# A change to a kernel

A Trainium2 kernel in raw Bass. Each change is traced through the code before it is run; then its result is given, and at the end why.

## The inputs

From the reference program:

~~~python
kernel_name = 'mk_decoder_preln_d4_seqx_r8_82c281'
~~~

The reference program's inputs, by name, type and shape:

~~~text
x: float32 [16, 128, 128]
ctx_1024: float32 [16, 77, 128]
itok_BxS2_0_2047: int32 [16, 77]
mask_SxS2_ff0: float32 [128, 77]
mask_BxS2_bf0: bool [16, 77]
L0_attn_ln1_g: float32 [128]
L0_attn_ln1_b: float32 [128]
L0_attn_ln2_g: float32 [128]
L0_attn_ln2_b: float32 [128]
L0_attn_W1: float32 [128, 512]
L0_attn_b1: float32 [512]
L0_attn_W2: float32 [512, 128]
L0_attn_b2: float32 [128]
L0_xattn_Wq: float32 [128, 128]
L0_xattn_bq: float32 [128]
L0_xattn_Wk: float32 [128, 128]
L0_xattn_bk: float32 [128]
L0_xattn_Wv: float32 [128, 128]
L0_xattn_bv: float32 [128]
L0_xattn_Wout: float32 [128, 128]
L0_xattn_bout: float32 [128]
L0_ffn_router_w: float32 [128, 8]
L0_ffn_router_b: float32 [8]
L0_ffn_w1: float32 [8, 128, 1024]
L0_ffn_b1: float32 [8, 1024]
L0_ffn_w2: float32 [8, 512, 128]
L0_ffn_b2: float32 [8, 128]
L1_attn_Wq: float32 [128, 128]
L1_attn_bq: float32 [128]
L1_attn_Wk: float32 [128, 128]
L1_attn_bk: float32 [128]
L1_attn_Wv: float32 [128, 128]
L1_attn_bv: float32 [128]
L1_attn_Wo: float32 [128, 128]
L1_attn_bo: float32 [128]
L1_xattn_Wq: float32 [128, 128]
L1_xattn_bq: float32 [128]
L1_xattn_Wk: float32 [128, 128]
L1_xattn_bk: float32 [128]
L1_xattn_Wv: float32 [128, 128]
L1_xattn_bv: float32 [128]
L1_xattn_Wo: float32 [128, 128]
L1_xattn_bo: float32 [128]
L1_ffn_qweights: int32 [6, 128, 128]
L1_ffn_scales: float32 [6, 128, 8]
L1_ffn_biases: float32 [6, 128]
L1_ffn_lora_a: float32 [6, 32, 128]
L1_ffn_lora_b: float32 [6, 128, 32]
L1_ffn_ln_gamma: float32 [3, 128]
L1_ffn_ln_beta: float32 [3, 128]
L2_attn_Wq: float32 [128, 128]
L2_attn_bq: float32 [128]
L2_attn_Wk: float32 [128, 128]
L2_attn_bk: float32 [128]
L2_attn_Wv: float32 [128, 128]
L2_attn_bv: float32 [128]
L2_attn_Wo: float32 [128, 128]
L2_attn_bo: float32 [128]
L2_attn_sample_idx: int32 [35]
L2_xattn_ln_gamma: float32 [128]
L2_xattn_ln_beta: float32 [128]
L2_xattn_w_q: float32 [128, 1024]
L2_xattn_w_kv: float32 [128, 2048]
L2_xattn_w_out: float32 [1024, 128]
L2_xattn_b_out: float32 [128]
L2_xattn_gate: float32 [1]
L2_ffn_U1: float32 [128, 32]
L2_ffn_V1: float32 [32, 512]
L2_ffn_b1: float32 [512]
L2_ffn_U2: float32 [512, 32]
L2_ffn_V2: float32 [32, 128]
L2_ffn_b2: float32 [128]
L3_attn_w_qkv: float32 [384, 128]
L3_attn_w_out: float32 [128, 128]
L3_xattn_Wk: float32 [128, 128]
L3_xattn_Wv: float32 [128, 128]
L3_xattn_bv: float32 [128]
L3_xattn_Wq: float32 [128, 128]
L3_xattn_bq: float32 [128]
L3_xattn_Wo: float32 [128, 128]
L3_xattn_bo: float32 [128]
L3_ffn_wg: float32 [8, 128]
L3_ffn_w1: float32 [8, 256, 128]
L3_ffn_w3: float32 [8, 256, 128]
L3_ffn_w2: float32 [8, 128, 256]
~~~

## The kernel

This version passes the check below. Parts that the changes do not touch are left out, as marked.

~~~python
from contextlib import ExitStack
import numpy as np
import concourse.bass as bass
from concourse import mybir
F32 = mybir.dt.float32
BF16 = mybir.dt.bfloat16
I32 = mybir.dt.int32
U8 = mybir.dt.uint8
ALU = mybir.AluOpType
ACT = mybir.ActivationFunctionType
AX = mybir.AxisListType
NB, S, D = 16, 128, 128
SC = 77
H, DH = 16, 8
U = 4
UA = 2
GA = UA * S
NG = NB // U
GT = U * S
WINDOW = 32
# ... lines 21 to 23 left out
NSAMP = 35
# ... lines 25 to 42 left out
WAT, WSPAN, _at = {}, {}, 0
for _block, _parts in WIDTHS:
    if _block == "L3_ffn":
        WHBM, WCOLS = _at + sum(n for _, n in _parts), _at
# ... lines 47 to 51 left out
    WSPAN[_block] = (_first, _at)
assert WSPAN["L3_ffn"][1] <= WSPAN["L0_ffn"][1]
COLS = [("L0a_g1", 1), ("L0a_b1", 1), ("L0a_fb", 4), ("L0x_bq", 1), ("L0x_bk", 1), ("L0x_bv", 1),
# ... lines 55 to 63 left out
    at, out = 0, {}
# ... lines 65 to 68 left out
CAT, NCOLS = offsets(COLS)
RAT, NROWS = offsets(ROWS)
KAT, NCONST = offsets(CONSTS)
NORM = dict(xg_ready=1, stats=U, moments=U, vareps=1, rstd=1, xn_ready=U, xnT_psum=1, xnT_ready=1)
HEADS = dict(xg_ready=1, stats=UA, moments=UA, vareps=1, rstd=1, xn_ready=UA, xnT_psum=1, xnT_ready=1,
             k_ready=4, v_ready=1, s_psum=8, s_max=8, s_sub=8, p_ready=8, pt_psum=8, pt_ready=8, o_psum=8,
             o_recip=UA, o_ready=UA, x_done=1)
QKV = dict(q_psum=1, q_ready=1, k_psum=1, v_psum=1, oT_psum=1, oT_ready=1, y_psum=1)
# ... lines 77 to 79 left out
def merged(*parts):
    out = {}
    for p in parts:
        for k, v in p.items():
            out[k] = out.get(k, 0) + v
    return out
LN = dict(stats=U, moments=U, vareps=1, rstd=1, xn_ready=U)
LNT = dict(xnT_psum=1, xnT_ready=1)
# ... lines 88 to 98 stand in the diff
                                      m_step=3, mT_psum=1, top=9, sel_psum=1, sel_ready=2, x_done=1)),
    "L2_attn": merged(HEADS, QKV, dict(vm_psum=1, vm_ready=1, o_mix=2 * UA)),
    "L2_xattn": merged(NORM, LN, dict(ctx_ready=1, q_psum=8, q_ready=8, k_psum=8, k_ready=8, v_psum=8,
                                           v_ready=8, s_psum=16, s_max=16, s_sub=16, p_ready=16, s_sum=16,
                                           s_rec=16, s_nrm=16, pt_psum=16, pt_ready=16, o_psum=16,
                                           oT_ready=16, y_psum=1, x_done=1)),
    "L2_ffn": merged(NORM, dict(q_psum=1, q_ready=1, f_psum=4, f_ready=4, o_psum=1, oT_ready=1, y_psum=1,
                                x_done=1)),
    "L3_attn": merged(NORM, PROJ, dict(q_psum=1, q_ready=1, k_psum=2, v_ready=2, elu_min=3, elu_exp=3, k_ready=2,
                                       s_psum=U, kv_ready=2 * U, o_psum=U, o_recip=2 * U, o_ready=U)),
    "L3_xattn": merged(NORM, PROJ, dict(ctx_ready=1, q_psum=1, q_ready=1, k_psum=1, k_ready=1, v_psum=1,
                                        v_ready=1, s_psum=1, s_max=1, s_sub=1, p_ready=1, s_sum=1, s_rec=1,
# ... lines 111 to 116 left out
NAMES = sorted({k for d in PER.values() for k in d})
BASE, _sum = {}, {n: 0 for n in NAMES}
_sum["x_done"] = 4
for _b in BLOCKS:
    BASE[_b] = dict(_sum)
    for _k, _v in PER[_b].items():
        _sum[_k] += GROUPS[_b] * _v
def build(nc, io):
    with ExitStack() as ctx:
        def sb(name, shape, dt=F32):
            return ctx.enter_context(nc.sbuf_tensor(name, shape, dt))
        def psum(name, shape, dt=F32):
# ... lines 129 to 134 stand in the diff
        setup_g = ctx.enter_context(nc.semaphore("setup_g"))
        setup_a = ctx.enter_context(nc.semaphore("setup_a"))
        lora_psum = ctx.enter_context(nc.semaphore("lora_psum"))
        passed_v = ctx.enter_context(nc.semaphore("passed_v"))
        passed_t = ctx.enter_context(nc.semaphore("passed_t"))
        stored = ctx.enter_context(nc.semaphore("stored"))
# ... lines 141 to 148 left out
        w_all = sb("w_all", [128, WCOLS])
        consts = sb("consts", [128, NCONST])
        cols = sb("cols", [128, NCOLS])
        rows = sb("rows", [1, NROWS])
        x = sb("x", [128, NB * D])
        ctxT = sb("ctxT", [128, NB * SC])
        ones = sb("ones", [128, 128])
        mean_w = sb("mean_w", [128, 128])
        neghalf = sb("neghalf", [128, U])
        window_bf = sb("window_bf", [128, S], BF16)
# ... lines 159 to 165 stand in the diff
        pad_u8 = pad_words[:, :].bitcast(U8)
        cmask = sb("cmask", [128, NB * SC])
        idx_i = sb("idx_i", [128, NSAMP], I32)
        idx_f = sb("idx_f", [128, 2, NSAMP])
        onehot = sb("onehot", [128, NSAMP])
        wt = sb("wt", [128, 768])
# ... lines 172 to 181 left out
        kTr = sb("kTr", [128, GT])
        kTx = sb("kTx", [128, U, 4, S])
        vx = sb("vx", [128, U, H, DH + 1])
# ... lines 185 to 192 stand in the diff
        on = sb("on", [128, GT])
        oT = sb("oT", [128, GT])
        on2, oT2 = on[:, 0:GA], oT[:, 0:GA]
        ctxg = sb("ctxg", [128, U * SC])
        ctxa = ctxg[:, :].rearrange("p (a k) -> p a k", a=2)
        xna, xnTa, qTa = [t[:, :].rearrange("p (a k) -> p a k", a=2) for t in (xn, xnT, qT)]
# ... lines 199 to 204 stand in the diff
        rm = sb("rm", [128, 6, U])
        xsT = sb("xsT", [128, U * NSAMP])
# ... lines 207 to 217 left out
        hold = w_all[:, WAT["L2x_wkv"][0]:WAT["L2x_wkv"][0] + NB * D]
        assert 8 * GT + 8 * U * SC <= 7168 and a0 + 7168 + U * 1024 <= WSPAN["L0_ffn"][1]
        ps = psum("ps", [128, 8, 512])
        psS = [ps[:, 0:2, :], ps[:, 2:4, :]]
        psT = ps[:, 4:6, :]
        psA, psB = ps[:, 6, :], ps[:, 7, :]
        bankS, bankT, bankM = [ps[:, 0, :], ps[:, 1, :]], [ps[:, 2, :], ps[:, 3, :]], [ps[:, 6, :], ps[:, 7, :]]
        bankO = [ps[:, 4, :], ps[:, 5, :]]
        def w(name, a=0, b=None):
            at, n = WAT[name]
            return w_all[:, at + a:at + (n if b is None else b)]
        def col(name, i=0):
            return cols[:, CAT[name][0] + i:CAT[name][0] + i + 1]
# ... lines 231 to 233 left out
        def const(name):
            at, n = KAT[name]
            return consts[:, at:at + n]
        ident, bdiag, bdiag16 = const("ident"), const("bdiag"), const("bdiag16")
        heads4, rank, part = const("heads4"), const("rank"), const("part")
        ones_row = ones[0:1, 0:128]
# ... lines 240 to 253 stand in the diff
            sp.dma_start(g2b[:, 1, :], io["ln2_b"].partition_broadcast(128)).then_inc(small_in, 16)
            sp.dma_start(gate[:, 0:1], io["gate"].partition_broadcast(128)).then_inc(small_in, 16)
# ... lines 256 to 263 stand in the diff
            a, z = WSPAN["L2_xattn"]
            sp.dma_start(w_all[:, a:z], io["w"][:, a:z]).then_inc(loaded["L2_xattn"], 16)
            sp.wait_ge(sem["x_done"], BASE["L2_ffn"]["x_done"])
            a, z = WSPAN["L3_ffn"]
            sp.dma_start(w_all[:, a:z], io["w"][:, WCOLS:WHBM]).then_inc(loaded["L3_ffn"], 16)
            sp.wait_ge(sem["x_done"], _sum["x_done"])
            sp.dma_start(io["out"], x[:, :]).then_inc(stored, 16)
            sp.wait_ge(stored, 16)
        def norm_dve(dve, at, r, src, dst, after=None):
# ... lines 273 to 285 left out
                                        ALU.subtract, ALU.mult).then_inc(sem["xn_ready"], 1)
# ... lines 287 to 308 left out
            nc.scalar.copy(dst[:, :], psA[:, :]).then_inc(sem["xnT_ready"], 1)
# ... lines 310 to 339 left out
        def turn_pe(pe, c, at, t):
            pe.wait_ge(*at("p_ready", t + 1))
            if at.has(t - 1):
                pe.wait_ge(*at("pt_ready", t - 1))
            for j in range(4):
# ... lines 345 to 376 stand in the diff
            else:
                keys = xt
# ... lines 379 to 391 stand in the diff
            ins.then_inc(sem["v_psum"], 1)
        def mean_next_pe(pe, c, nxt, o):
            pe.wait_ge(*nxt("v_ready", 1))
            pe.wait_ge(*nxt("q_ready", 1))
            for u in range(UA):
                ins = nc.tensor.matmul(bankM[0][:, u * 128:(u + 1) * 128], mean_w[:, :],
                                       vx[:, UA * o + u, :, 0:DH], start=True, stop=True)
# ... lines 399 to 404 stand in the diff
        def out_pe(pe, c, prev):
            pe.wait_ge(*prev("oT_ready", 1))
            for u in range(UA):
                dst = bankO[1][:, u * S:(u + 1) * S]
                nc.tensor.matmul(dst, oT2[:, u * S:(u + 1) * S], w(c.pre + "_wo"), start=True, stop=False)
                ins = nc.tensor.matmul(dst, ones_row, row(c.pre + "_bo"), start=False, stop=True)
# ... lines 411 to 470 stand in the diff
            mx = smx[:, t % 2, 0:4]
            dve.wait_ge(*cur("s_psum", t + 1))
            if c.mask:
                m = cmask[:, bass.ts(cur.g * UA + u, SC)].unsqueeze(1).broadcast_to([128, 4, SC])
                nc.vector.tensor_tensor(sv, sv, m, ALU.add).then_inc(sem["s_mask"], 1)
                dve.wait_ge(*cur("s_mask", t + 1))
            nc.vector.tensor_reduce(mx, sv, AX.X, ALU.max).then_inc(sem["s_max"], 1)
            dve.wait_ge(*cur("s_max", t + 1))
            if cur.has(t - 3):
                dve.wait_ge(*cur("pt_psum", t - 3))
            nc.vector.tensor_tensor(p4[:, t % 4, 0:4 * c.nk].rearrange("p (j k) -> p j k", j=4), sv,
                                    mx.unsqueeze(2).broadcast_to([128, 4, c.nk]),
                                    ALU.subtract).then_inc(sem["s_sub"], 1)
        def finish_dve(dve, c, at, u):
            dve.wait_ge(*at("o_psum", 4 * u + 4))
            ov = bankO[u][:, 0:H * (DH + 1)].rearrange("p (h e) -> p h e", h=H)
            nc.vector.reciprocal(rec[:, u, :], ov[:, :, DH]).then_inc(sem["o_recip"], 1)
            dve.wait_ge(*at("o_recip", u + 1))
            dv = on2[:, u * S:(u + 1) * S]
            dh = dv.rearrange("p (h e) -> p h e", h=H)
            rb = rec[:, u, :].unsqueeze(2).broadcast_to([128, H, DH])
            if c.kind == "top":
                nc.vector.tensor_tensor(rec[:, u, :], rec[:, u, :], sel_all[:, 0, bass.ts(at.g * UA + u, H)],
                                        ALU.mult).then_inc(sem["o_mix"], 1)
                dve.wait_ge(*at("o_mix", 2 * u + 1))
                nc.vector.tensor_tensor(dh, ov[:, :, 0:DH], rb, ALU.mult).then_inc(sem["o_mix"], 1)
                dve.wait_ge(*at("o_mix", 2 * u + 2))
                nc.vector.tensor_tensor(dv, dv, vmean[at.par][:, u * S:(u + 1) * S],
                                        ALU.add).then_inc(sem["o_ready"], 1)
            else:
                nc.vector.tensor_tensor(dh, ov[:, :, 0:DH], rb, ALU.mult).then_inc(sem["o_ready"], 1)
        def load_next_dve(dve, c, nxt, cur):
# ... lines 503 to 507 left out
            nc.vector.tensor_copy(xg[:, 0:GA], x[:, bass.ts(nxt.g, GA)]).then_inc(sem["xg_ready"], 1)
# ... lines 509 to 511 left out
            dve.wait_ge(*nxt("stats", UA))
# ... lines 513 to 515 left out
            dve.wait_ge(*nxt("moments", UA))
            nc.vector.tensor_scalar(ve[:, 0:UA], mv[:, 0:UA, 1], EPS, None, ALU.add).then_inc(sem["vareps"], 1)
        def norm_next_dve(dve, c, nxt, o):
            dve.wait_ge(*nxt("rstd", 1))
# ... lines 520 to 564 stand in the diff
                                    bankM[0][:, 0:GA].rearrange("p (n e) -> p n e", e=DH),
                                    sel_all[:, 1, bass.ts(nxt.g, UA * H)].unsqueeze(2).broadcast_to([128, UA * H, DH]),
                                    ALU.mult).then_inc(sem["vm_ready"], 1)
        def group_dve(dve, c, cur, prev, nxt, par):
# ... lines 569 to 596 stand in the diff
                    if nxt.has(-1, per=1):
                        pool.wait_ge(*nxt("v_psum", -1))
                    nc.gpsimd.tensor_copy(ctxa[:, 1 - par, :],
# ... lines 600 to 605 stand in the diff
                return Counts(block_name, g, par)
            body(eng, c, None, None, counts(0, 0), 1)
            body(eng, c, counts(0, 0), None, counts(1, 1), 0)
            with eng.Fori(0, (n - 2) // 2) as i:
                for k in range(2):
                    par = (1 + k) % 2
                    body(eng, c, counts(2 * i + (k + 1), par), counts(2 * i + k, 1 - par),
                         counts(2 * i + (k + 2), 1 - par), par)
# ... lines 614 to 619 stand in the diff
            "L1_attn": Heads("L1a", S, kind="rope"),
            "L1_xattn": Heads("L1x", SC, kind="cross"),
            "L2_attn": Heads("L2a", S, kind="top"),
# ... lines 623 to 626 left out
        def project_pe(pe, at, wo, bo):
            pe.wait_ge(*at("o_ready", U))
# ... lines 629 to 632 left out
        def rows_pe(pe, at, lhs, wo, bo, ready, dst=psA):
# ... lines 634 to 642 left out
                nc.scalar.copy(oT[:, :], psB[:, :]).then_inc(sem["oT_ready"], 1)
            else:
                nc.scalar.activation(oT[:, :], psB[:, :], ACT.Identity, bias=bv).then_inc(sem["oT_ready"], 1)
        def residual_dve(dve, at, g, k=1, bank=psA):
            dve.wait_ge(*at("y_psum", k))
            nc.vector.tensor_tensor(x[:, bass.ts(g, GT)], xg[:, :], bank[:, :], ALU.add).then_inc(sem["x_done"], 1)
# ... lines 649 to 674 left out
            nc.vector.tensor_copy(on[:, :], hold[:, bass.ts(g, GT)]).then_inc(sem["hold_ready"], 1)
# ... lines 676 to 682 left out
            nc.vector.tensor_tensor(v3, v3, gain, ALU.mult).then_inc(sem["x_done"], 1)
            dve.wait_ge(*at("x_done", 1))
            nc.vector.tensor_tensor(v3, v3, shift, ALU.add).then_inc(sem["x_done"], 1)
            dve.wait_ge(*at("x_done", 2))
            nc.vector.tensor_tensor(x[:, bass.ts(g, GT)], xg[:, :], xn[:, :], ALU.add).then_inc(sem["x_done"], 1)
# ... lines 688 to 752 left out
                nc.vector.tensor_copy(x[:, bass.ts(g, GT)], acc[:, :]).then_inc(sem["x_done"], 1)
# ... lines 754 to 865 left out
            nc.vector.tensor_tensor(x[:, bass.ts(g, GT)], xg[:, :], xn[:, :], ALU.add).then_inc(sem["x_done"], 1)
# ... lines 867 to 922 left out
            nc.vector.tensor_copy(cand[:, 0, :], psT[0:U * H, 0, 0:S]).then_inc(sem["top"], 1)
# ... lines 924 to 926 left out
                nc.vector.max(top8[:, r, :], cand[:, r, :]).then_inc(sem["top"], 1)
                dve.wait_ge(*at("top", 2 + 2 * r))
                met_dve(dve)
                nc.vector.match_replace(cand[:, r + 1, :], top8[:, r, :], cand[:, r, :], GONE).then_inc(sem["top"], 1)
# ... lines 931 to 937 left out
            nc.vector.match_replace(cand[:, 4, :], top8[:, 3, :], cand[:, 3, :], GONE).then_inc(sem["top"], 1)
            dve.wait_ge(*at("top", 8))
            nc.vector.tensor_scalar(cand[:, 4, :], cand[:, 4, :], GONE, None, ALU.is_equal).then_inc(sem["top"], 1)
# ... lines 941 to 946 left out
            dve.sem_inc(sem["x_done"], 1)
# ... lines 948 to 953 left out
                                 start=True, stop=True).then_inc(sem["k_psum"], 1)
# ... lines 955 to 960 left out
                                 stop=True).then_inc(sem["v_psum"], 1)
# ... lines 962 to 967 left out
                                 start=True, stop=True).then_inc(sem["q_psum"], 1)
# ... lines 969 to 1002 left out
                ins.then_inc(sem["o_psum"], 1)
# ... lines 1004 to 1023 left out
                nc.scalar.copy(kT8[:, b, :], psS[0][:, b % 2, 0:U * SC]).then_inc(sem["k_ready"], 1)
# ... lines 1025 to 1027 left out
                nc.scalar.copy(v8[0:SC, u, c * 512:(c + 1) * 512], psS[1][0:SC, c, :]).then_inc(sem["v_ready"], 1)
# ... lines 1029 to 1033 left out
                nc.scalar.mul(qT8[:, b, :], psT[:, b % 2, :], float(DX) ** -0.5).then_inc(sem["q_ready"], 1)
# ... lines 1035 to 1039 left out
                    nc.scalar.activation(pv, pv, ACT.Exp).then_inc(sem["p_ready"], 1)
# ... lines 1041 to 1052 left out
                    nc.scalar.copy(dst, psB[:, 0:256]).then_inc(sem["oT_ready"], 1)
# ... lines 1054 to 1068 left out
                                        ALU.subtract).then_inc(sem["s_sub"], 1)
# ... lines 1070 to 1086 left out
                                           in1=xg[:, :], op0=ALU.mult, op1=ALU.add).then_inc(sem["x_done"], 1)
# ... lines 1088 to 1103 left out
            ins.then_inc(sem["o_psum"], 1)
# ... lines 1105 to 1112 left out
            nc.scalar.copy(qT[0:32, :], psB[0:32, :]).then_inc(sem["q_ready"], 1)
# ... lines 1114 to 1118 left out
            nc.scalar.copy(oT[0:32, :], psB[0:32, :]).then_inc(sem["oT_ready"], 1)
# ... lines 1120 to 1130 left out
                ins.then_inc(sem["k_psum"], 1)
# ... lines 1132 to 1145 left out
                                 kvm[:, u % 2, :], start=True, stop=True).then_inc(sem["o_psum"], 1)
# ... lines 1147 to 1155 left out
                nc.scalar.copy(dst, src).then_inc(sem["v_ready"], 1)
# ... lines 1157 to 1170 left out
                                           op0=ALU.max, op1=ALU.add).then_inc(sem["q_ready"], 1)
# ... lines 1172 to 1178 left out
                                               op0=ALU.max, op1=ALU.add).then_inc(sem["k_ready"], 1)
# ... lines 1180 to 1196 left out
                                        ALU.mult).then_inc(sem["o_ready"], 1)
# ... lines 1198 to 1201 left out
                             stop=True).then_inc(sem["k_psum"], 1)
# ... lines 1203 to 1205 left out
            ins.then_inc(sem["v_psum"], 1)
# ... lines 1207 to 1228 left out
            nc.scalar.copy(kTr[:, 0:U * SC], psS[0][:, 0, 0:U * SC]).then_inc(sem["k_ready"], 1)
            act.wait_ge(*at("v_psum", 1))
            nc.scalar.copy(xm[0:SC, :], psS[1][0:SC, 0, :]).then_inc(sem["v_ready"], 1)
# ... lines 1232 to 1236 left out
                                 scale=float(np.float32(1.0) / np.sqrt(np.float32(D)))).then_inc(sem["p_ready"], 1)
# ... lines 1238 to 1240 left out
        def l3_xattn_dve(dve, at, g):
# ... lines 1242 to 1248 left out
                                    ALU.subtract).then_inc(sem["s_sub"], 1)
# ... lines 1250 to 1254 left out
            nc.vector.tensor_tensor(pv, pv, rec[:, 0, 4:8].unsqueeze(2).broadcast_to([128, U, SC]),
                                    ALU.mult).then_inc(sem["s_nrm"], 1)
            residual_dve(dve, at, g)
        PROGRAM = {
# ... lines 1259 to 1265 left out
            "L3_xattn": (l3_xattn_pe, l3_xattn_act, l3_xattn_dve, cross_pool),
            "L3_ffn": (l3_ffn_pe, l3_ffn_act, l3_ffn_dve, norm_only_pool),
# ... lines 1268 to 1284 stand in the diff
                    run_heads(pe, b, HEADS_PROGRAM[0], HEADS_OF[b])
                    continue
                with pe.Fori(0, NG) as g:
# ... lines 1288 to 1308 stand in the diff
                with pool.Fori(0, NG) as g:
                    PROGRAM[b][3](pool, Counts(b, g), g)
# ... lines 1311 to 1350 stand in the diff
                with dve.Fori(0, NG) as g:
                    PROGRAM[b][2](dve, Counts(b, g), g)
# ... lines 1353 to 1358 left out
def shape_constants():
    i = np.arange(128)
    cos = np.ones((128, S), np.float32)
    sin = np.zeros((128, S), np.float32)
# ... lines 1363 to 1371 left out
        ident=np.eye(128), bdiag=(i[:, None] // DH == i[None, :] // DH),
        bdiag16=(i[:, None] // DH == np.arange(H)[None, :]), heads4=((i[:, None] // DH) % 4 == np.arange(4)[None, :]),
        heads4s=((i[:, None] // DH) % 4 == np.arange(4)[None, :]) * SCALE8, cos=cos, sin=sin, window=np.where(np.abs(i[:, None] - i[None, :]) <= WINDOW, 0.0, -1e9),
# ... lines 1375 to 1442 left out
~~~

## The check

Each version is built for the chip and then run in the instruction-level simulator with its race detector on. The run must end, and the outputs must be finite and agree with the reference within bounds. A version can fail by a data race, a semaphore race, a deadlock, NaN or inf, wrong values, a read of memory that it has not written, or a refusal by the build. The simulator fills memory that was never written with NaN and refuses most reads of bytes that still belong to an earlier tile.

## Change 1, to the kernel above

~~~diff
--- before.py
+++ after.py
@@ -88,11 +88,11 @@
 EXPERTS0 = dict(gv_psum=E0 * 4, sg_ready=E0 * 4, h_ready=E0 * 4, ye_psum=E0, acc=E0 * U)
 EXPERTS3 = dict(gv_psum=E3 * 2, sg_ready=E3 * 2, h_ready=E3 * 2, ye_psum=E3, acc=E3 * U)
 PER = {
-    "L0_attn": HEADS,
+    "L0_attn": merged(HEADS, dict(hold_ready=1)),
     "L0_attn_ff": merged(NORM, LN, dict(hold_ready=1, f_psum=4, f_ready=4, y_psum=1, x_done=3)),
     "L0_xattn": merged(HEADS, QKV, dict(ctx_ready=1, s_mask=8)),
     "L0_ffn": merged(NORM, EXPERTS0, dict(r_psum=1, r_step=5, x_done=1)),
-    "L1_attn": merged(HEADS, {k: v for k, v in QKV.items() if k != "q_ready"}, dict(rope=6)),
+    "L1_attn": merged(HEADS, {k: v for k, v in QKV.items() if k != "q_ready"}, dict(rope=6, k_psum=1)),
     "L1_xattn": merged(HEADS, QKV, dict(ctx_ready=1)),
     "L1_ffn": merged(NORM, times(LN, 3), times(LNT, 5), dict(y_psum=6, h_res=3, x_done=1)),
     "L2_attn_pick": merged(NORM, dict(q_psum=1, q_ready=1, smp_psum=2, smp_ready=5, smps_psum=4, smp_red=16,
@@ -129,6 +129,7 @@
             return ctx.enter_context(nc.psum_tensor(name, shape, dt))
         sem = {n: ctx.enter_context(nc.semaphore(n)) for n in NAMES}
         loaded = {b: ctx.enter_context(nc.semaphore("loaded_" + b)) for b in LOADS}
+        first_in = ctx.enter_context(nc.semaphore("first_in"))
         small_in = ctx.enter_context(nc.semaphore("small_in"))
         x_in = ctx.enter_context(nc.semaphore("x_in"))
         setup_v = ctx.enter_context(nc.semaphore("setup_v"))
@@ -159,7 +160,7 @@
         ident_bf = sb("ident_bf", [128, 128], BF16)
         g2b = sb("g2b", [128, 2, D])
         gate = sb("gate", [128, 2])
-        kbias = cols[:, CAT["L0x_bk"][0]:CAT["L0x_bk"][0] + 1]
+        kb4 = sb("kb4", [128, 3, 4])
         heads4s = consts[:, KAT["heads4s"][0]:KAT["heads4s"][0] + 4]
         amask = sb("amask", [128, SC])
         pad_words = sb("pad_words", [128, NB * SC // 4], I32)
@@ -185,8 +186,6 @@
         smx = sb("smx", [128, 2, 8])
         p = sb("p", [128, 2, 8 * S])
         pT = sb("pT", [128, 2, 8, S])
-        qw = pT[:, 0, 0:6, :].rearrange("p j s -> p (j s)").bitcast(I32)
-        scl = pT[:, 1, 0:6, :].rearrange("p j s -> p (j s)")
         p4 = p[:, :, :].rearrange("p a (b k) -> p (a b) k", b=2)
         pT4 = pT[:, :, :, :].rearrange("p a (b j) s -> p (a b) j s", b=2)
         rec = sb("rec", [128, 2, H])
@@ -199,6 +198,8 @@
         fT = sb("fT", [128, 2, 4, GT])
         rope1, rope2 = fT[:, 1, 0:2, :], fT[:, 1, 2:4, :]
         sg = sb("sg", [128, 2, GT])
+        qw = wt[:, :].bitcast(I32)
+        scl = sg[:, :, :].rearrange("p a t -> p (a t)")[:, 0:768]
         acc = sb("acc", [128, GT])
         gates = sb("gates", [128, U, 8])
         rt = sb("rt", [128, 6, U, 8])
@@ -240,14 +241,16 @@
         def un(t, u):
             return t[:, u * 128:(u + 1) * 128]
         block = ctx.enter_context(nc.Block())
-        NSMALL = 13
+        SMALL = 11
+        SETUP_G = 13
         @block.sync
         def _(sp):
+            sp.dma_start(consts[:, :], io["consts"]).then_inc(first_in, 16)
             sp.dma_start(x[:, :], io["x"]).then_inc(x_in, 16)
-            sp.dma_start(consts[:, :], io["consts"]).then_inc(small_in, 16)
             sp.dma_start(cols[:, :], io["cols"]).then_inc(small_in, 16)
             sp.dma_start(rows[:, :], io["rows"]).then_inc(small_in, 16)
-            sp.dma_start(ctxT[:, :], io["ctxT"]).then_inc(small_in, 16)
+            a, z = WSPAN["L0_attn"]
+            sp.dma_start(w_all[:, a:z], io["w"][:, a:z]).then_inc(loaded["L0_attn"], 16)
             sp.dma_start(amask[:, :], io["amask"]).then_inc(small_in, 16)
             sp.dma_start(pad_words[:, :], io["pad"].partition_broadcast(128)).then_inc(small_in, 16)
             sp.dma_start(g2b[:, 0, :], io["ln2_g"].partition_broadcast(128)).then_inc(small_in, 16)
@@ -256,8 +259,9 @@
             sp.dma_start(idx_i[:, :], io["idx"].partition_broadcast(128)).then_inc(small_in, 16)
             sp.dma_start(qw, io["qw"]).then_inc(small_in, 16)
             sp.dma_start(scl, io["scl"]).then_inc(small_in, 16)
+            sp.dma_start(ctxT[:, :], io["ctxT"]).then_inc(small_in, 16)
             for b in LOADS:
-                if b not in ("L2_xattn", "L3_ffn"):
+                if b not in ("L0_attn", "L2_xattn", "L3_ffn"):
                     a, z = WSPAN[b]
                     sp.dma_start(w_all[:, a:z], io["w"][:, a:z]).then_inc(loaded[b], 16)
             sp.wait_ge(sem["x_done"], BASE["L0_xattn"]["x_done"])
@@ -345,32 +349,30 @@
                 ins = nc.tensor.transpose(bankT[t % 2][0:c.nk, j * S:(j + 1) * S],
                                           p4[:, t % 4, j * c.nk:(j + 1) * c.nk], ident)
             ins.then_inc(sem["pt_psum"], 1)
-        def value_pe(pe, c, at, par, t, nxt=None):
+        def value_pe(pe, c, at, par, t):
             u, quarter = divmod(t, 4)
             pe.wait_ge(*at("pt_ready", t + 1))
             if t == 0:
                 pe.wait_ge(*at("v_ready", 1))
             if t == 4 and c.project and at.has(0):
                 pe.wait_ge(*at("x_done", 0))
-            if t == 4 and c.kind == "rope" and nxt:
-                pe.wait_ge(*nxt("rope", 6))
             for j in range(4):
                 h = 4 * quarter + j
                 ins = nc.tensor.matmul(bankO[u][:, h * (DH + 1):(h + 1) * (DH + 1)], pT4[0:c.nk, t % 4, j, :],
                                        vx[0:c.nk, UA * par + u, h, :], start=True, stop=True)
             ins.then_inc(sem["o_psum"], 1)
-        def flip_next_pe(pe, c, nxt, o):
+        def flip_next_pe(pe, c, nxt, cur, o):
+            if cur and c.project:
+                pe.wait_ge(*cur("vm_ready" if c.kind == "top" else "v_ready", 1))
             for u in range(UA):
                 pe.wait_ge(*nxt("xn_ready", u + 1))
                 ins = nc.tensor.transpose(bankM[0][:, u * S:(u + 1) * S], xna[:, o, u * S:(u + 1) * S], ident)
             ins.then_inc(sem["xnT_psum"], 1)
-        def project_next_pe(pe, c, nxt, prev, o):
+        def project_next_pe(pe, c, nxt, o):
             if c.window:
                 return
             pe.wait_ge(*nxt("xnT_ready", 1))
             xt = xnTa[:, o, :]
-            if prev:
-                pe.wait_ge(*prev("oT_ready", 1))
             if c.cross:
                 pe.wait_ge(*nxt("ctx_ready", 1))
                 keys = ctxa[:, o, :]
@@ -379,13 +381,15 @@
             nc.tensor.matmul(bankM[1][:, 0:UA * c.nk], w(c.pre + "_wk"), keys, start=True,
                              stop=True).then_inc(sem["k_psum"], 1)
             if c.kind == "rope":
-                nc.tensor.matmul(bankM[1][:, 256:512], w("L1a_wkr"), keys, start=True, stop=True)
-                nc.tensor.matmul(bankM[0][:, 256:512], w("L1a_wq"), xt, start=True, stop=True)
-                nc.tensor.matmul(bankO[1][:, 256:512], w("L1a_wqr"), xt, start=True,
-                                 stop=True).then_inc(sem["q_psum"], 1)
-            else:
-                nc.tensor.matmul(bankM[0][:, 256:512], w(c.pre + "_wq"), xt, start=True,
-                                 stop=True).then_inc(sem["q_psum"], 1)
+                nc.tensor.matmul(bankM[1][:, 256:512], w("L1a_wkr"), keys, start=True,
+                                 stop=True).then_inc(sem["k_psum"], 1)
+                nc.tensor.matmul(bankM[0][:, 0:256], w("L1a_wqr"), xt, start=True, stop=True)
+            nc.tensor.matmul(bankM[0][:, 256:512], w(c.pre + "_wq"), xt, start=True,
+                             stop=True).then_inc(sem["q_psum"], 1)
+            if c.kind != "rope":
+                values_next_pe(pe, c, nxt, o)
+        def values_next_pe(pe, c, nxt, o):
+            keys = ctxa[:, o, :] if c.cross else xnTa[:, o, :]
             for u in range(UA):
                 ins = nc.tensor.matmul(bankM[0][0:c.nk, u * 128:(u + 1) * 128], keys[:, u * c.nk:(u + 1) * c.nk],
                                        w(c.pre + "_wv"), start=True, stop=True)
@@ -399,6 +403,10 @@
             ins.then_inc(sem["vm_psum"], 1)
         def turn_out_pe(pe, c, prev, nxt):
             pe.wait_ge(*prev("o_ready", UA))
+            if nxt and c.kind == "rope":
+                pe.wait_ge(*nxt("rope", 3))
+            elif nxt:
+                pe.wait_ge(*nxt("k_ready", 4))
             for u in range(UA):
                 ins = nc.tensor.transpose(bankM[1][:, u * S:(u + 1) * S], on2[:, u * S:(u + 1) * S], ident)
             ins.then_inc(sem["oT_psum"], 1)
@@ -411,60 +419,90 @@
             ins.then_inc(sem["y_psum"], 1)
         def group_pe(pe, c, cur, prev, nxt, par):
             for t in range(8):
+                if t == 6 and prev and c.project:
+                    turn_out_pe(pe, c, prev, nxt)
                 if cur:
                     score_pe(pe, c, cur, par, t)
-                if t >= 2 and cur:
-                    turn_pe(pe, c, cur, t - 2)
-                if t < 2 and prev:
-                    turn_pe(pe, c, prev, t + 6)
                 if t >= 3 and cur:
-                    value_pe(pe, c, cur, par, t - 3, nxt)
+                    turn_pe(pe, c, cur, t - 3)
                 if t < 3 and prev:
-                    value_pe(pe, c, prev, 1 - par, t + 5)
-                if t == 4 and nxt:
-                    flip_next_pe(pe, c, nxt, 1 - par)
-                if t == 4 and prev and c.project:
-                    turn_out_pe(pe, c, prev, nxt)
-                if t == 5 and nxt:
-                    project_next_pe(pe, c, nxt, prev, 1 - par)
-                if t == 5 and prev and c.project:
-                    out_pe(pe, c, prev)
+                    turn_pe(pe, c, prev, t + 5)
+                if t >= 5 and cur:
+                    value_pe(pe, c, cur, par, t - 5)
+                if t < 5 and prev:
+                    value_pe(pe, c, prev, 1 - par, t + 3)
+                if t == 2 and nxt:
+                    flip_next_pe(pe, c, nxt, cur, 1 - par)
+                if t == 3 and nxt:
+                    project_next_pe(pe, c, nxt, 1 - par)
+                if t == 6 and nxt and c.kind == "rope":
+                    pe.wait_ge(*nxt("rope", 6))
+                    values_next_pe(pe, c, nxt, 1 - par)
                 if t == 6 and nxt and c.kind == "top":
                     mean_next_pe(pe, c, nxt, 1 - par)
+                if t == 7 and prev and c.project:
+                    out_pe(pe, c, prev)
+        def v2(t, n=S):
+            return t.rearrange("p (u k) -> p u k", u=UA)
+        def expand_next_act(act, c, nxt, o, js):
+            dst = kTx[:, UA * o:UA * o + UA, :, :]
+            for j in js:
+                if c.window:
+                    src, scale, bias = v2(xnTa[:, o, :]), heads4, 0.0
+                elif c.kind == "rope":
+                    src, scale, bias = v2(rope1[:, 1, 0:GA]), heads4, 0.0
+                else:
+                    b = KBIAS.index(c.pre)
+                    src, scale, bias = v2(bankM[1][:, 0:UA * c.nk]), heads4s if c.mask else heads4, kb4[:, b, j:j + 1]
+                nc.scalar.activation(dst[:, :, j, 0:c.nk], src, ACT.Identity, bias=bias,
+                                     scale=scale[:, j:j + 1]).then_inc(sem["k_ready"], 1)
         def group_act(act, c, cur, prev, nxt, par):
             o = 1 - par
+            expand_at = 5 if c.kind == "rope" else 4
             for t in range(8):
-                if cur:
-                    act.wait_ge(*cur("s_sub", t + 1))
-                    pv = p4[:, t % 4, 0:4 * c.nk]
-                    nc.scalar.activation(pv, pv, ACT.Exp, scale=c.scale).then_inc(sem["p_ready"], 1)
-                at, i = (cur, t - 2) if t >= 2 else (prev, t + 6)
+                at, i = (cur, t - 3) if t >= 3 else (prev, t + 5)
                 if at:
                     act.wait_ge(*at("pt_psum", i + 1))
                     if at.has(i - 3):
                         act.wait_ge(*at("o_psum", i - 3))
                     nc.scalar.copy(pT4[0:c.nk, i % 4, :, :].rearrange("p j s -> p (j s)"),
                                    bankT[i % 2][0:c.nk, :]).then_inc(sem["pt_ready"], 1)
-                if t == 4 and nxt:
+                if cur:
+                    act.wait_ge(*cur("s_sub", t + 1))
+                    pv = p4[:, t % 4, 0:4 * c.nk]
+                    nc.scalar.activation(pv, pv, ACT.Exp, scale=c.scale).then_inc(sem["p_ready"], 1)
+                if t == 2 and nxt:
                     act.wait_ge(*nxt("xnT_psum", 1))
                     nc.scalar.copy(xnTa[:, o, :], bankM[0][:, 0:GA]).then_inc(sem["xnT_ready"], 1)
+                if t == 4 and nxt and c.kind in ("cross", "top"):
+                    act.wait_ge(*nxt("v_psum", 1))
+                    nc.scalar.activation(qTa[:, o, :], bankM[0][:, 256:512], ACT.Identity,
+                                         bias=col(c.pre + "_bq")).then_inc(sem["q_ready"], 1)
+                if nxt and expand_at <= t < expand_at + 2:
+                    if t == expand_at:
+                        if c.window:
+                            act.wait_ge(*nxt("xnT_ready", 1))
+                        elif c.kind == "rope":
+                            act.wait_ge(*nxt("rope", 3))
+                        else:
+                            act.wait_ge(*nxt("k_psum", 1))
+                    a = 2 * (t - expand_at)
+                    expand_next_act(act, c, nxt, o, (a, a + 1))
+                if t == (7 if c.kind == "rope" else 5) and nxt:
+                    if prev:
+                        act.wait_ge(*prev("o_psum", 8))
                     if c.window:
-                        nc.scalar.copy(vx[:, UA * o:UA * o + UA, :, 0:DH].rearrange("p u h e -> p (u h) e"),
-                                       xna[:, o, :].rearrange("p (n e) -> p n e", e=DH)).then_inc(sem["v_ready"], 1)
-                if t == 4 and prev and c.project:
+                        act.wait_ge(*nxt("xn_ready", UA))
+                        src = xna[:, o, :]
+                    else:
+                        act.wait_ge(*nxt("v_psum", 1))
+                        src = bankM[0][0:c.nk, 0:GA]
+                    nc.scalar.copy(vx[0:c.nk, UA * o:UA * o + UA, :, 0:DH].rearrange("p u h e -> p (u h) e"),
+                                   src.rearrange("p (n e) -> p n e", e=DH)).then_inc(sem["v_ready"], 1)
+                if t == 6 and prev and c.project:
                     act.wait_ge(*prev("oT_psum", 1))
                     nc.scalar.activation(oT2[:, :], bankM[1][:, 0:GA], ACT.Identity,
                                          bias=col(c.pre + "_bv")).then_inc(sem["oT_ready"], 1)
-                if t == (7 if c.kind == "rope" else 5) and nxt and not c.window:
-                    act.wait_ge(*nxt("v_psum", 1))
-                    if c.kind == "rope":
-                        act.wait_ge(*nxt("rope", 6))
-                    else:
-                        nc.scalar.activation(qTa[:, o, :], bankM[0][:, 256:512], ACT.Identity,
-                                             bias=col(c.pre + "_bq")).then_inc(sem["q_ready"], 1)
-                    nc.scalar.copy(vx[0:c.nk, UA * o:UA * o + UA, :, 0:DH].rearrange("p u h e -> p (u h) e"),
-                                   bankM[0][0:c.nk, 0:GA].rearrange("p (n e) -> p n e", e=DH)
-                                   ).then_inc(sem["v_ready"], 1)
         def softmax_dve(dve, c, cur, t):
             u = t // 4
             sv = bankS[t % 2][:, 0:4 * c.nk].rearrange("p (j k) -> p j k", j=4)
@@ -520,45 +558,22 @@
             for u in range(UA):
                 nc.vector.tensor_scalar(xna[:, o, u * S:(u + 1) * S], xg[:, u * S:(u + 1) * S], mv[:, u, 0:1],
                                         rstd[:, u:u + 1], ALU.subtract, ALU.mult).then_inc(sem["xn_ready"], 1)
-        def v2(t, n=S):
-            return t.rearrange("p (u k) -> p u k", u=UA)
-        def expand_next_dve(dve, c, nxt, o):
-            dst = kTx[:, UA * o:UA * o + UA, :, :]
-            if c.window:
-                dve.wait_ge(*nxt("xnT_ready", 1))
-                for j in range(4):
-                    nc.vector.tensor_scalar(dst[:, :, j, :], v2(xnTa[:, o, :]), heads4[:, j:j + 1], None,
-                                            ALU.mult).then_inc(sem["k_ready"], 1)
-            elif c.kind == "rope":
-                cosb = const("cos").unsqueeze(1).broadcast_to([128, UA, S])
-                sinb = const("sin").unsqueeze(1).broadcast_to([128, UA, S])
+        def rope_next_dve(dve, c, nxt, o, q):
+            cosb = const("cos").unsqueeze(1).broadcast_to([128, UA, S])
+            sinb = const("sin").unsqueeze(1).broadcast_to([128, UA, S])
+            if q:
                 dve.wait_ge(*nxt("q_psum", 1))
-                dve.wait_ge(*nxt("v_psum", 1))
-                k = 0
-                for bank, rbank, a, b, q in ((bankM[1][:, 0:256], bankM[1], "L1a_bk", "L1a_bkr", 1),
-                                             (bankM[0][:, 256:512], bankO[1], "L1a_bq", "L1a_bqr", 0)):
-                    nc.vector.scalar_tensor_tensor(out=v2(rope1[:, q, 0:GA]), in0=v2(bank), scalar=col(a),
-                                                   in1=cosb, op0=ALU.add, op1=ALU.mult).then_inc(sem["rope"], 1)
-                    nc.vector.scalar_tensor_tensor(out=v2(rope2[:, q, 0:GA]), in0=v2(rbank[:, 256:512]), scalar=col(b),
-                                                   in1=sinb, op0=ALU.add, op1=ALU.mult).then_inc(sem["rope"], 1)
-                    dve.wait_ge(*nxt("rope", k + 2))
-                    to = rope1[:, 1, 0:GA] if q else qTa[:, o, :]
-                    nc.vector.tensor_tensor(to, rope1[:, q, 0:GA], rope2[:, q, 0:GA], ALU.add).then_inc(sem["rope"], 1)
-                    k += 3
-                dve.wait_ge(*nxt("rope", 6))
-                for j in range(4):
-                    nc.vector.tensor_scalar(dst[:, :, j, :], v2(rope1[:, 1, 0:GA]), heads4[:, j:j + 1], None,
-                                            ALU.mult).then_inc(sem["k_ready"], 1)
+                bank, rbank, a, b, k, to = bankM[0][:, 256:512], bankM[0][:, 0:256], "L1a_bq", "L1a_bqr", 3, qTa[:, o, :]
             else:
-                dve.wait_ge(*nxt("k_psum", 1))
-                for j in range(4):
-                    if c.mask:
-                        nc.vector.tensor_scalar(dst[:, :, j, 0:c.nk], v2(bankM[1][:, 0:UA * c.nk]), kbias[:, 0:1],
-                                                heads4s[:, j:j + 1], ALU.add, ALU.mult).then_inc(sem["k_ready"], 1)
-                    else:
-                        nc.vector.tensor_scalar(dst[:, :, j, 0:c.nk], v2(bankM[1][:, 0:UA * c.nk]),
-                                                col(c.pre + "_bk"), heads4[:, j:j + 1], ALU.add,
-                                                ALU.mult).then_inc(sem["k_ready"], 1)
+                dve.wait_ge(*nxt("k_psum", 2))
+                bank, rbank, a, b, k, to = (bankM[1][:, 0:256], bankM[1][:, 256:512], "L1a_bk", "L1a_bkr", 0,
+                                            rope1[:, 1, 0:GA])
+            nc.vector.scalar_tensor_tensor(out=v2(rope1[:, 0, 0:GA]), in0=v2(bank),
+                                           scalar=col(a), in1=cosb, op0=ALU.add, op1=ALU.mult).then_inc(sem["rope"], 1)
+            nc.vector.scalar_tensor_tensor(out=v2(rope2[:, q, 0:GA]), in0=v2(rbank), scalar=col(b),
+                                           in1=sinb, op0=ALU.add, op1=ALU.mult).then_inc(sem["rope"], 1)
+            dve.wait_ge(*nxt("rope", k + 2))
+            nc.vector.tensor_tensor(to, rope1[:, 0, 0:GA], rope2[:, q, 0:GA], ALU.add).then_inc(sem["rope"], 1)
         def mean_next_dve(dve, c, nxt, o):
             dve.wait_ge(*nxt("vm_psum", 1))
             nc.vector.tensor_tensor(vmean[o].rearrange("p (n e) -> p n e", e=DH),
@@ -569,28 +584,29 @@
             for t in range(8):
                 if cur:
                     softmax_dve(dve, c, cur, t)
-                if t == 2 and nxt:
+                if t == 0 and nxt:
                     load_next_dve(dve, c, nxt, cur)
-                if t == 3 and prev:
+                if t == 1 and prev:
+                    finish_dve(dve, c, prev, 0)
+                if t == 1 and nxt:
+                    norm_next_dve(dve, c, nxt, 1 - par)
+                if t in (4, 5) and nxt and c.kind == "rope":
+                    if t == 5:
+                        dve.wait_ge(*nxt("rope", 3))
+                    rope_next_dve(dve, c, nxt, 1 - par, t - 4)
+                if t == 5 and prev:
                     finish_dve(dve, c, prev, 1)
-                    if c.window:
-                        dve.wait_ge(*prev("o_ready", UA))
-                        nc.vector.tensor_tensor(hold[:, bass.ts(prev.g, GA)], on2[:, :], xna[:, 1 - par, :],
-                                                ALU.add).then_inc(sem["x_done"], 1)
-                if t == 3 and nxt:
-                    if c.window and prev:
-                        dve.wait_ge(*prev("x_done", 1))
-                    norm_next_dve(dve, c, nxt, 1 - par)
-                if t == 6 and prev and c.project:
+                if t == 6 and prev and c.window:
+                    dve.wait_ge(*prev("o_ready", UA))
+                    dve.wait_ge(*prev("hold_ready", 1))
+                    hs = hold[:, bass.ts(prev.g, GA)]
+                    nc.vector.tensor_tensor(hs, hs, on2[:, :], ALU.add).then_inc(sem["x_done"], 1)
+                if t == 7 and nxt and c.kind == "top":
+                    mean_next_dve(dve, c, nxt, 1 - par)
+                if t == 7 and prev and c.project:
                     dve.wait_ge(*prev("y_psum", 1))
                     xs = x[:, bass.ts(prev.g, GA)]
                     nc.vector.tensor_tensor(xs, xs, bankO[1][:, 0:GA], ALU.add).then_inc(sem["x_done"], 1)
-                if t == 6 and nxt:
-                    expand_next_dve(dve, c, nxt, 1 - par)
-                if t == 7 and cur:
-                    finish_dve(dve, c, cur, 0)
-                if t == 7 and nxt and c.kind == "top":
-                    mean_next_dve(dve, c, nxt, 1 - par)
         def group_pool(pool, c, cur, prev, nxt, par):
             if nxt:
                 if c.cross:
@@ -600,6 +616,10 @@
                                           ctxT[:, bass.ts(nxt.g, UA * SC)]).then_inc(sem["ctx_ready"], 1)
                 pool.wait_ge(*nxt("vareps", 1))
                 nc.gpsimd.tensor_tensor(rstd[:, 0:UA], ve[:, 0:UA], neghalf[:, 0:UA], ALU.pow).then_inc(sem["rstd"], 1)
+                if c.window:
+                    pool.wait_ge(*nxt("xn_ready", UA))
+                    nc.gpsimd.tensor_copy(hold[:, bass.ts(nxt.g, GA)],
+                                          xna[:, 1 - par, :]).then_inc(sem["hold_ready"], 1)
         def run_heads(eng, block_name, body, c):
             n = GROUPS[block_name]
             def counts(g, par):
@@ -614,6 +634,7 @@
             last = (n - 1) % 2
             body(eng, c, counts(n - 1, last), counts(n - 2, 1 - last), None, last)
             body(eng, c, None, counts(n - 1, last), None, 1 - last)
+        KBIAS = ["L0x", "L1x", "L2a"]
         HEADS_OF = {
             "L0_attn": Heads("L0a", S, 1.0, "window"),
             "L0_xattn": Heads("L0x", SC, 1.0, "cross", mask=True),
@@ -1268,17 +1289,25 @@
         }
         @block.tensor
         def _(pe):
-            pe.wait_ge(small_in, 16 * 12)
-            pe.wait_ge(loaded["L1_ffn"], 16)
+            pe.wait_ge(first_in, 16)
             pe.wait_ge(setup_v, 1)
-            for i in range(6):
-                bank = psS[i // 4][:, 0, (i % 4) * 128:(i % 4) * 128 + 128]
-                ins = nc.tensor.matmul(bank, w("L1f_la", i * 128, i * 128 + 128)[0:32, :],
-                                       w("L1f_lb", i * 128, i * 128 + 128)[0:32, :], start=True, stop=True)
-            ins.then_inc(lora_psum, 1)
+            pe.wait_ge(setup_g, 1)
             for b in BLOCKS:
-                if b in loaded:
+                if b == "L0_attn_ff":
+                    pe.wait_ge(small_in, 16 * SMALL)
+                if b == "L1_ffn":
                     pe.wait_ge(loaded[b], 16)
+                    pe.wait_ge(sem["x_done"], BASE[b]["x_done"])
+                    for i in range(6):
+                        bank = psS[i // 4][:, 0, (i % 4) * 128:(i % 4) * 128 + 128]
+                        ins = nc.tensor.matmul(bank, w("L1f_la", i * 128, i * 128 + 128)[0:32, :],
+                                               w("L1f_lb", i * 128, i * 128 + 128)[0:32, :], start=True, stop=True)
+                    ins.then_inc(lora_psum, 1)
+                    pe.wait_ge(setup_v, 3)
+                if b in loaded and b != "L0_attn":
+                    pe.wait_ge(loaded[b], 16)
+                if b == "L0_attn_ff":
+                    pe.wait_ge(loaded["L0_attn"], 16)
                 if b == "L2_attn_pick":
                     pe.wait_ge(loaded["L2_attn"], 16)
                 if b in HEADS_OF:
@@ -1288,21 +1317,53 @@
                     PROGRAM[b][0](pe, Counts(b, g), g)
         @block.scalar
         def _(act):
-            act.wait_ge(small_in, 16 * 12)
-            nc.scalar.activation(gate[:, 1:2], gate[:, 0:1], ACT.Tanh).then_inc(setup_a, 1)
-            act.wait_ge(setup_v, 1)
+            act.wait_ge(first_in, 16)
+            act.wait_ge(setup_g, 1)
             for b in BLOCKS:
+                if b == "L0_attn_ff":
+                    act.wait_ge(small_in, 16 * SMALL)
+                    nc.scalar.activation(gate[:, 1:2], gate[:, 0:1], ACT.Tanh).then_inc(setup_a, 1)
+                if b == "L0_xattn":
+                    act.wait_ge(setup_g, SETUP_G)
                 if b in HEADS_OF:
                     run_heads(act, b, HEADS_PROGRAM[1], HEADS_OF[b])
                     continue
                 with act.Fori(0, NG) as g:
                     PROGRAM[b][1](act, Counts(b, g), g)
+        def setup_pool(pool):
+            pool.wait_ge(small_in, 16 * SMALL)
+            for i, pre in enumerate(KBIAS):
+                h4 = heads4s if pre == "L0x" else heads4
+                nc.gpsimd.tensor_scalar(kb4[:, i, :], h4, col(pre + "_bk"), None, ALU.mult).then_inc(setup_g, 1)
+            nc.gpsimd.tensor_scalar(cmask[:, :], pad_u8, -3.0e38, 4.0, ALU.mult, ALU.mult).then_inc(setup_g, 1)
+            pool.wait_ge(setup_g, 5)
+            nc.gpsimd.tensor_tensor(cmask[:, :].rearrange("p (b k) -> p b k", b=NB),
+                                    cmask[:, :].rearrange("p (b k) -> p b k", b=NB),
+                                    amask[:, :].unsqueeze(1).broadcast_to([128, NB, SC]),
+                                    ALU.add).then_inc(setup_g, 1)
+            nc.gpsimd.tensor_copy(idx_f[:, 0, :], idx_i[:, :]).then_inc(setup_g, 1)
+            pool.wait_ge(setup_g, 7)
+            nc.gpsimd.tensor_scalar(idx_f[:, 1, :], idx_f[:, 0, :], 0.0, float(S), ALU.is_lt,
+                                    ALU.mult).then_inc(setup_g, 1)
+            pool.wait_ge(setup_g, 8)
+            nc.gpsimd.tensor_tensor(idx_f[:, 0, :], idx_f[:, 0, :], idx_f[:, 1, :], ALU.add).then_inc(setup_g, 1)
+            pool.wait_ge(setup_g, 9)
+            nc.gpsimd.tensor_scalar(idx_f[:, 1, :], idx_f[:, 0, :], 0.0, float(S - 1), ALU.max,
+                                    ALU.min).then_inc(setup_g, 1)
+            pool.wait_ge(setup_g, 10)
+            nc.gpsimd.tensor_scalar(onehot[:, :], idx_f[:, 1, :], part, None, ALU.is_equal).then_inc(setup_g, 1)
+            nc.gpsimd.tensor_scalar(wt[:, :], qw, 1.0 / 7.5, -1.0, ALU.mult, ALU.add).then_inc(setup_g, 1)
+            pool.wait_ge(setup_g, 12)
+            nc.gpsimd.tensor_tensor(wt[:, :], wt[:, :], scl, ALU.mult).then_inc(setup_g, 1)
         @block.gpsimd
         def _(pool):
-            nc.gpsimd.memset(neghalf[:, :], -0.5).then_inc(setup_g, 1)
+            nc.gpsimd.memset(neghalf[:, :], -0.5)
+            nc.gpsimd.memset(mean_w[:, :], 1.0 / S)
+            nc.gpsimd.memset(vx[:, :, :, :], 1.0).then_inc(setup_g, 1)
             pool.wait_ge(setup_g, 1)
-            pool.wait_ge(small_in, 16 * 12)
             for b in BLOCKS:
+                if b == "L0_attn_ff":
+                    setup_pool(pool)
                 if b in HEADS_OF:
                     run_heads(pool, b, HEADS_PROGRAM[3], HEADS_OF[b])
                     continue
@@ -1311,40 +1372,23 @@
         @block.vector
         def _(dve):
             nc.vector.memset(ones[:, :], 1.0)
-            nc.vector.memset(mean_w[:, :], 1.0 / S)
-            dve.wait_ge(small_in, 16 * 12)
+            dve.wait_ge(first_in, 16)
             nc.vector.tensor_copy(window_bf[:, :], const("window"))
-            nc.vector.tensor_copy(ident_bf[:, :], ident)
-            nc.vector.memset(vx[:, :, :, :], 1.0).then_inc(setup_v, 1)
-            nc.vector.tensor_scalar(cmask[:, :], pad_u8, -3.0e38, 4.0, ALU.mult, ALU.mult).then_inc(setup_v, 1)
-            dve.wait_ge(setup_v, 2)
-            nc.vector.tensor_tensor(cmask[:, :].rearrange("p (b k) -> p b k", b=NB),
-                                    cmask[:, :].rearrange("p (b k) -> p b k", b=NB),
-                                    amask[:, :].unsqueeze(1).broadcast_to([128, NB, SC]),
-                                    ALU.add).then_inc(setup_v, 1)
-            nc.vector.tensor_copy(idx_f[:, 0, :], idx_i[:, :]).then_inc(setup_v, 1)
-            dve.wait_ge(setup_v, 4)
-            nc.vector.tensor_scalar(idx_f[:, 1, :], idx_f[:, 0, :], 0.0, float(S), ALU.is_lt,
-                                    ALU.mult).then_inc(setup_v, 1)
-            dve.wait_ge(setup_v, 5)
-            nc.vector.tensor_tensor(idx_f[:, 0, :], idx_f[:, 0, :], idx_f[:, 1, :], ALU.add).then_inc(setup_v, 1)
-            dve.wait_ge(setup_v, 6)
-            nc.vector.tensor_scalar(idx_f[:, 1, :], idx_f[:, 0, :], 0.0, float(S - 1), ALU.max,
-                                    ALU.min).then_inc(setup_v, 1)
-            dve.wait_ge(setup_v, 7)
-            nc.vector.tensor_scalar(onehot[:, :], idx_f[:, 1, :], part, None, ALU.is_equal).then_inc(setup_v, 1)
-            nc.vector.tensor_scalar(wt[:, :], qw, 1.0 / 7.5, -1.0, ALU.mult, ALU.add).then_inc(setup_v, 1)
-            dve.wait_ge(setup_v, 9)
-            nc.vector.tensor_tensor(wt[:, :], wt[:, :], scl, ALU.mult).then_inc(setup_v, 1)
-            dve.wait_ge(setup_v, 10)
-            dve.wait_ge(lora_psum, 1)
-            nc.vector.tensor_tensor(wt[:, 0:512], wt[:, 0:512], psS[0][:, 0, :], ALU.add)
-            nc.vector.tensor_tensor(wt[:, 512:768], wt[:, 512:768], psS[1][:, 0, 0:256], ALU.add).then_inc(setup_v, 1)
-            dve.wait_ge(setup_v, 11)
-            dve.wait_ge(setup_a, 1)
+            nc.vector.tensor_copy(ident_bf[:, :], ident).then_inc(setup_v, 1)
+            dve.wait_ge(setup_g, 1)
             dve.wait_ge(x_in, 16)
             dve.sem_inc(sem["x_done"], 4)
             for b in BLOCKS:
+                if b == "L0_attn_ff":
+                    dve.wait_ge(small_in, 16 * SMALL)
+                    dve.wait_ge(setup_a, 1)
+                if b == "L0_xattn":
+                    dve.wait_ge(setup_g, SETUP_G)
+                if b == "L1_ffn":
+                    dve.wait_ge(lora_psum, 1)
+                    nc.vector.tensor_tensor(wt[:, 0:512], wt[:, 0:512], psS[0][:, 0, :], ALU.add).then_inc(setup_v, 1)
+                    nc.vector.tensor_tensor(wt[:, 512:768], wt[:, 512:768], psS[1][:, 0, 0:256],
+                                            ALU.add).then_inc(setup_v, 1)
                 if b in HEADS_OF:
                     run_heads(dve, b, HEADS_PROGRAM[2], HEADS_OF[b])
                     continue
~~~

### Trace

1. Hunks, in order.
- PER: `hold_ready=1` joins L0_attn; L1_attn gains one `k_psum`.
- `first_in` is new. `kb4` [128,3,4] replaces `kbias`.
- `qw` moves from `pT` to `wt`, `scl` from `pT` to `sg`.
- DMA order, `SMALL = 11`, `SETUP_G = 13`.
- PE: `value_pe`, flip, project, `values_next_pe`, `turn_out_pe`, new lags in `group_pe`; banks 0-7.
- ACT: expansion of `kTx`, copy before Exp, `vx` copy. DVE: `rope_next_dve`, moved finish, load, norm and hold.
- Pool: hold copy, `setup_pool`. Engine preambles; LoRA moved to L1_ffn.

2. Setup counts. `small_in` gets cols, rows, amask, pad, two g2b, gate, idx, qw, scl, ctxT: 11, equal to `SMALL`. `setup_g`: memsets 1, three kb4 gives 4, cmask 5 (wait 5), add 6, idx copy 7 (wait 7), 8, 9, 10 with a wait each, onehot 11, wt 12 (wait 12), product 13. Every wait needs all earlier increments, all from Pool. `setup_v` is 1, then 3 after the two LoRA adds; PE waits 3. Counts agree.

3. First reads. L0_attn uses `consts` (`first_in`), `x` (`x_in`), `vx` and `neghalf` (`setup_g` 1) and `window_bf` (`setup_v` 1); kind window has no `w` or `col` use in the printed group code. `kb4` and `cmask` are read in L0_xattn after `setup_g` 13 on ACT and DVE. `ctxa` is copied by Pool after `setup_pool` waited for all 11 loads. Is `wt` written before the LoRA add? DVE passed `setup_g` 13 earlier. `kb4` adds 48 bytes. `scl` needs 768 of `sg`'s 1024 columns; L0_attn_ff has no `sg_ready` in PER, and `sg` use by the printed L0_attn code is nil. The new Pool operands are all SBUF.

4. Key arithmetic. Old: (k + bk)·heads4. New ACT: scale·k + bias with bias = heads4·bk, or heads4s for L0x. The values match, and ScalarE takes [128,1] pointer scale and bias (the Trainium skill, ScalarE page). `KBIAS.index` finds L0x, L1x and L2a; window and rope take 0.0.

5. `p4`, `pT4` and `bankT`. At t=7 with cur, softmax writes slot 3 after `pt_psum` 4, that is turn 3, issued by PE at t=6. ACT at t=7 copies i=4 into slot 0, waiting for `o_psum` 1 (value 0, PE t=5). Turn 4 writes bankT[0] after `pt_ready` 3. Carry: prev turns 5,6,7 at t=0,1,2; prev values 3..7 at t=0..4. All eight occur once.

6. `bankO[0]`: is value 0 of cur at t=5 after `finish_dve(prev,0)`, DVE t=1? PE at t=5 first runs turn 2, needing `p_ready` 3, hence `s_sub` 3, issued by DVE at t=2 after the finish; VectorE is strict FIFO (the Trainium skill, PSUM page), and softmax also waits on its own `s_max` in between. Ordered. `bankO[1]`: value 4 at t=1 waits `x_done(at,0)`, the previous residual. For window, turn 6 just before it needs `s_sub` 7, DVE t=6, after finish 1 at t=5.

7. `bankM[0]`, middle trip, cross: flip t=2 waits cur `v_ready`, ACT copies, project waits `xnT_ready`, writes q then v; ACT reads both only after `v_psum`. Top: mean waits `v_ready` and `q_ready`, and the next flip waits `vm_ready`. Rope: qr and q fill columns 0:512, DVE reads after `q_psum`, PE writes values at t=6 after `rope` 6, and the next flip waits `v_ready`. Window flip has no such wait; score for the intervening group consumes `kTx`, which ACT writes after its `xnT` copy (the score lines are left out). No engine shares the bank unordered.

8. `bankM[1]`: the removed `oT_ready` wait in project. Does project at t=3 overwrite bank 7 while ACT reads oT? `out_pe` at t=7 of the preceding body already waited for that `oT_ready`. `turn_out_pe` waits `k_ready` 4 or `rope` 3 of nxt, covering ACT's or DVE's key reads. The first body has no prev: the next score follows the keys, and rope's values waited `rope` 6.

9. Rope. `k_psum` is two per group, matching two increments; `rope` is six, 3 then 3, with internal waits 2, 3 and 5. `rope1[:, 0]` is reused for q only after the `rope` 3 wait. `k_ready` now follows only `rope` 3, so could score read `qTa` early? PE waited `rope` 6 at t=6 of the earlier body. That line closes it.

10. `vx` slot o: ACT waits `prev("o_psum", 8)`, value 7 at PE t=4, so the old readers are done. `vmean[o]` is written at DVE t=7, after finish 1 at t=5 read it.

11. Window hold. Pool copies `xna` of group g in body g-1; DVE rewrites that slot for g+2 in body g+1 at t=1, while its `hold_ready(g)` wait comes only at t=6. Is the read safe? norm waits `rstd(g+2)`, set by a Pool `pow` issued after the copy. The Trainium skill (GPSIMD page) warns that Pool instructions are no barrier between cores, but each core starts the next only after its own share, and completion needs all eight; so that `pow`'s completion includes the copies. ACT's `vx` read of the slot precedes `v_ready`, value 0, `o_psum` 4 and the finish issued just before norm. The hold add waits `hold_ready`; Pool's next copies touch other slices. L0_attn_ff's DVE increments of `hold_ready` follow DVE's wait for all Pool ones.

12. Deadlock trip at t=6. turn_out waits finish 1 (DVE t=5, needing score 5 and value 7, both issued) and `k_ready` 4 (ACT t=5, needing turn 2, PE t=5). ACT t=6 waits turn 3 and `oT_psum`, both PE t=6. PE t=7 `out_pe` needs ACT t=6; DVE t=7 needs PE t=6 and t=7. At t=1, finish 0 needs value 3 at PE t=0, needing `pt_ready` 4 from ACT t=6 of the body before. No cycle.

13. LoRA at L1_ffn writes banks 0 and 2 after `x_done` reaches its base, which follows all L1_xattn readers; PE then waits `setup_v` 3. `hold` lies in the L2x span, whose DMA waits until L0_attn_ff ends.

14. Forecast: no fault found. The riskiest access is Pool's late read of `xna`, closed by `dve.wait_ge(*nxt("rstd", 1))`; the remaining doubt is in left-out lines such as the score waits and the unseen users of `sg`. A pass is expected.

Verdict before the run: it passes the check (chance of passing: 83 in 100).

### Result

The version passed the check.

## Why change 1 passed

A near version failed with a data race:

~~~text
PsumBankConflict: PSUM bank conflict (core 0): PE WRITE(ps) and the earlier Activation READ(ps) both use PSUM bank 6, partitions 0-31, and nothing orders them: the earlier instruction is Activation instruction #204 and engine PE is only synchronized with Activation instructions through #203.
Prior Instruction I-5136 : ACT TensorCopy wait:S[v_psum]>=1 out=[dt.float32@vx_set:[[576, 77], [9, 32], [1, 8]]] in=[dt.float32@ps_set+3072:[[4096, 77], [1, 256]]]  update:S[v_ready]++1
[cut]
~~~

From that version to this one:

~~~diff
--- before.py
+++ after.py
@@ -362,5 +362,7 @@
                                        vx[0:c.nk, UA * par + u, h, :], start=True, stop=True)
             ins.then_inc(sem["o_psum"], 1)
-        def flip_next_pe(pe, c, nxt, o):
+        def flip_next_pe(pe, c, nxt, cur, o):
+            if cur and c.project:
+                pe.wait_ge(*cur("vm_ready" if c.kind == "top" else "v_ready", 1))
             for u in range(UA):
                 pe.wait_ge(*nxt("xn_ready", u + 1))
@@ -431,5 +433,5 @@
                     value_pe(pe, c, prev, 1 - par, t + 3)
                 if t == 2 and nxt:
-                    flip_next_pe(pe, c, nxt, 1 - par)
+                    flip_next_pe(pe, c, nxt, cur, 1 - par)
                 if t == 3 and nxt:
                     project_next_pe(pe, c, nxt, 1 - par)
~~~

The fragile place is `bankM[0]`, bank 6. It takes the flipped `xn` of the next group and also holds the current group's projected values, which ACT copies into `vx`.

In the older kernel `value_pe(pe, c, cur, par, t - 3, nxt)` ran value 0 at t = 3, with `if t == 0: pe.wait_ge(*at("v_ready", 1))`. The flip came at t = 4, so for the cross, top and rope kinds ACT's copy had finished first. The change puts the flip at t = 2 and value 0 at t = 5, so that wait now comes too late.

The new line in `flip_next_pe`, `pe.wait_ge(*cur("vm_ready" if c.kind == "top" else "v_ready", 1))`, restores the order. For "top" it names `vm_ready`, because `mean_next_dve` also reads bank 6 after ACT.

The near version differs only by that wait and the `cur` argument. Its message names ACT's copy from `ps_set+3072` (6 × 512) over 77 partitions, updating `v_ready`. The PE side is cut; likely it is the flip's transpose. The rule is the message's: PE and ACT use bank 6 and nothing orders them. The Trainium skill (PSUM) says that such a pair raises a hardware error when the two accesses overlap in time; no chip run is shown.

The trace in hindsight. The forecast was right. Step 7 decided it: "flip t=2 waits cur `v_ready`", with the next flip waiting for `vm_ready` in the "top" kind, is the very wait that the near version lacks. The recounts agree: 11 loads, `setup_g` 13, prev turns 5 to 7 and prev values 3 to 7, LoRA in banks 0 and 2. The window case of step 7, the first-body case of step 8 and the later users of `sg` in step 3 rested on left-out lines. The `hold_ready` increment behind the last sentence of step 11 is printed: it stands on the `nc.vector.tensor_copy` from `hold` to `on`, so it is DVE's. The pass shows that the checker met no fault there; it settles nothing about the chip.

To carry over. When a software pipeline moves a PE write into a shared PSUM bank ahead of a later stage, check whether the wait that ordered the bank's last reader sat in that stage, and for each kind name the semaphore of the true last reader.
